# A change to a kernel

A Trainium2 kernel in raw Bass. Each change is traced through the code before it is run; then its result is given, and at the end why.

## The inputs

The reference program's inputs, by name, type and shape:

~~~text
L0_attn_x: float32 [8, 1024, 256]
L0_attn_Wg: float32 [384, 256]
L0_attn_Wi: float32 [384, 256]
L0_attn_conv_w: float32 [384, 1, 4]
L0_attn_conv_b: float32 [384]
L0_attn_lru_Wi: float32 [384, 384]
L0_attn_lru_bi: float32 [384]
L0_attn_lru_Wg: float32 [384, 384]
L0_attn_lru_bg: float32 [384]
L0_attn_lam: float32 [384]
L0_attn_Wo: float32 [256, 384]
L0_ffn_W_r: float32 [256, 256]
L0_ffn_W_k: float32 [256, 256]
L0_ffn_W_v: float32 [256, 256]
L0_ffn_mu_r: float32 [256]
L0_ffn_mu_k: float32 [256]
~~~

## The kernel

This version passes the check below. Parts that the changes do not touch are left out, as marked.

~~~python
from contextlib import ExitStack
import concourse.bass as bass
from concourse import mybir
ALU = mybir.AluOpType
ACT = mybir.ActivationFunctionType
F32 = mybir.dt.float32
F32R = mybir.dt.float32r
P = 128
T = 512
TT = T // P
TAPS = 4
HALO = TAPS - 1
EPS = 1e-5
PARTS = 2
PT = T // PARTS
WARM_UP = 22
BIAS_STEPS = 3
SETUP_STEPS = 21
def param_columns(D, H):
    kd, kh = D // P, H // P
    at, out = 0, {}
    for name, n in (("conv_w", kh * TAPS), ("conv_b", kh), ("bi", kh), ("bg", kh), ("lam", kh),
# ... lines 23 to 34 left out
def hawk_rwkv_block(nc: bass.Bass, x: bass.AP, weights: bass.AP, params: bass.AP, out: bass.AP, D, H):
    NTOK = x.shape[0]
    GROUPS = NTOK // T
    SEQS = GROUPS // 2
    KD, KH = D // P, H // P
    PCOL, _ = param_columns(D, H)
    WCOL, WTOTAL = weight_columns(D, H)
    assert T == 512 and KD == 2 and KH == 3 and GROUPS % 2 == 0 and WTOTAL == 4 * KH * T
    x_groups = x.rearrange("(g j p) d -> g p j d", p=P, j=TT)
    out_groups = out.rearrange("(g j p) d -> g p j d", p=P, j=TT)
    with ExitStack() as ctx:
        def sb(name, shape, dt=F32):
            return ctx.enter_context(nc.sbuf_tensor(name, shape, dt))
        def sem(name):
            return ctx.enter_context(nc.semaphore(name))
        def sems(name, n):
            return [sem(f"{name}{k}") for k in range(n)]
        psA = ctx.enter_context(nc.psum_tensor("psA", [P, KH, T], F32))
        psB = ctx.enter_context(nc.psum_tensor("psB", [P, KH, T], F32))
        psC = ctx.enter_context(nc.psum_tensor("psC", [P, KD, T], F32))
        psV = psA[:, 0:KD, :].rearrange("p a (b d) -> p (a b) d", d=D)
        psCt = psC[:, :, :].rearrange("p a (b d) -> p (a b) d", d=D)
        w_hi = sb("w_hi", [P, WTOTAL], F32R)
        w_lo = sb("w_lo", [P, WTOTAL], F32R)
        par = sb("par", [P, params.shape[1]])
# ... lines 60 to 62 left out
        half_c = sb("half_c", [P, KH])
        full_c = sb("full_c", [P, KH])
        sp = sb("sp", [P, 8, KH])
        beta_bias = sb("beta_bias", [P, 1])
        minus_half = sb("minus_half", [P, TT])
        x_in = [sb(f"x_in{k}", [P, TT, D]) for k in range(2)]
# ... lines 69 to 73 left out
        tanh_r = sb("tanh_r", [P, TT, D])
        acc = [sb(f"acc{k}", [P, TT, D]) for k in range(2)]
# ... lines 76 to 85 left out
        ksq_hi = sb("ksq_hi", [P, KD, T], F32R)
        ksq_lo = sb("ksq_lo", [P, KD, T], F32R)
# ... lines 88 to 91 left out
        hb = [sb(f"hb{k}", [P, KH, T]) for k in range(2)]
        a2 = sb("a2", [P, KH, T])
        alpha = sb("alpha", [P, KH, T])
        z = [sb(f"z{k}", [P, KH, T]) for k in range(2)]
        z_hi = sb("z_hi", [P, KH, T], F32R)
        z_lo = sb("z_lo", [P, KH, T], F32R)
        h_last = sb("h_last", [P, KH])
        stage = [z[0], z[1], hb[0], hb[1]]
        SLAB = KH * T
        W_V_COLUMNS = (WCOL["W_v"][0], WCOL["W_v"][0] + WCOL["W_v"][1] * WCOL["W_v"][2])
        def scaled_parts(lo, hi):
            a, b = W_V_COLUMNS
            return [(lo, a, 1.0), (a, b, 0.5), (b, hi, 1.0)] if lo < a < b < hi else [(lo, hi, 1.0)]
        def pcol(name, k=0, n=1):
            at = PCOL[name][0]
            return par[:, at + k:at + k + n]
        def weight(tile, name, k, a, b):
            at, _, n = WCOL[name]
            return tile[:, at + k * n + a:at + k * n + b]
        w_loaded = sems("w_loaded", 4)
        p_loaded = sem("p_loaded")
        w_hi_ready = sem("w_hi_ready")
        w_lo_ready = sems("w_lo_ready", 4)
        w_v_lo_ready = sem("w_v_lo_ready")
        setup_dve = sem("setup_dve")
        setup_act = sem("setup_act")
        setup_pool = sem("setup_pool")
        x_first = sems("x_first", TT)
        x_loaded = sems("x_loaded", 2)
        out_stored = sems("out_stored", 2)
        stats_ready = sem("stats_ready")
# ... lines 123 to 156 left out
        rg_taken = sems("rg_taken", KH)
        alpha_ready = sem("alpha_ready")
# ... lines 159 to 163 left out
        z_ready = sem("z_ready")
        z_hi_ready = sem("z_hi_ready")
        z_lo_ready = sem("z_lo_ready")
        v_ready = sem("v_ready")
        v_taken = sem("v_taken")
        resid_added = sem("resid_added")
        o_ready = sem("o_ready")
        out_ready = sem("out_ready")
        end_beta = sem("end_beta")
        end_xb = sem("end_xb")
        end_h = sem("end_h")
        end_z = sem("end_z")
        end_z_hi = sem("end_z_hi")
        end_z_lo = sem("end_z_lo")
        end_o = sem("end_o")
        end_out = sem("end_out")
        end_stored = sem("end_stored")
        def for_all_groups(eng, step):
            step(0, 0, 0, 0, False)
            step(1, 0, 1, 1, False)
            with eng.Fori(1, SEQS - 1) as seq:
                step(seq * 2, seq, 0, 2, False)
                step(seq * 2 + 1, seq, 1, 2, False)
            step(GROUPS - 2, SEQS - 1, 0, 2, False)
            step(GROUPS - 1, SEQS - 1, 1, 2, True)
        block = ctx.enter_context(nc.Block())
        @block.sync
        def _(sp_eng):
            def load_x(g, odd):
                sp_eng.dma_start(x_in[odd][:, :, :],
                                 x_groups[bass.ds(g, 1)].rearrange("g p j d -> (g p) j d")
                                 ).then_inc(x_loaded[odd], 16)
            def store(g, odd):
                sp_eng.wait_ge(out_ready, g + 1)
                sp_eng.dma_start(out_groups[bass.ds(g, 1)].rearrange("g p j d -> (g p) j d"),
                                 acc[odd][:, :, :]).then_inc(out_stored[odd], 16)
            for j in range(TT):
                sp_eng.dma_start(x_in[0][:, j, :], x[j * P:(j + 1) * P, :]).then_inc(x_first[j], 16)
            for k in range(4):
                sp_eng.dma_start(stage[k][:, :, :].rearrange("p a b -> p (a b)"),
                                 weights[:, k * SLAB:(k + 1) * SLAB]).then_inc(w_loaded[k], 16)
            load_x(1, 1)
            def step(g, seq, odd, ago, last):
                if not (isinstance(g, int) and g + 2 >= GROUPS):
                    sp_eng.wait_ge(resid_added, g + 1)
                    load_x(g + 2, odd)
                if ago:
                    store(g - 1, 1 - odd)
            for_all_groups(sp_eng, step)
            for n in range(PARTS):
                sp_eng.wait_ge(end_out, n + 1)
                tiles = slice(n * TT // PARTS, (n + 1) * TT // PARTS)
                sp_eng.dma_start(out_groups[GROUPS - 1][:, tiles, :], acc[1][:, tiles, :]).then_inc(end_stored, 16)
            sp_eng.wait_ge(out_stored[0], 16 * SEQS)
            sp_eng.wait_ge(out_stored[1], 16 * (SEQS - 1))
            sp_eng.wait_ge(end_stored, 16 * PARTS)
        @block.tensor
        def _(pe):
            def product(dst, name, m, rhs_hi, rhs_lo, lo_sem, count):
                _, K, _ = WCOL[name]
# ... lines 224 to 227 left out
                if lo_sem is not None:
                    pe.wait_ge(lo_sem, count)
                for k in range(K):
                    mm = nc.tensor.matmul(dst, weight(w_hi, name, k, a, b), rhs_lo[:, k, :],
                                          start=False, stop=(k == K - 1))
                return mm
            def product_by_token(dst, name, lhs_hi, lhs_lo, tiles=range(TT)):
                _, K, n = WCOL[name]
                for j in tiles:
                    t = slice(j * P, (j + 1) * P)
                    for k in range(K):
                        nc.tensor.matmul(dst[:, j, :], lhs_hi[:, k, t], weight(w_hi, name, k, 0, n),
                                         start=(k == 0), stop=False)
                        nc.tensor.matmul(dst[:, j, :], lhs_hi[:, k, t], weight(w_lo, name, k, 0, n),
                                         start=False, stop=False)
                    for k in range(K):
                        mm = nc.tensor.matmul(dst[:, j, :], lhs_lo[:, k, t], weight(w_hi, name, k, 0, n),
                                              start=False, stop=(k == K - 1))
                return mm
            def transpose_input(g, first):
                if not first:
                    pe.wait_ge(xn_ready, g)
                    pe.wait_ge(r_taken, g)
                for j in range(TT):
                    if first:
                        pe.wait_ge(xn_first[j], 1)
                    for k in range(KD):
                        mm = nc.tensor.transpose(psC[:, k, j * P:(j + 1) * P], xn[:, j, k * P:(k + 1) * P],
                                                 ident[:, :])
                mm.then_inc(xt_ready, 1)
            def project(g):
                pe.wait_ge(z_hi_ready, g + 1)
                pe.wait_ge(z_lo_ready, g + 1)
                product_by_token(psCt, "Wo", z_hi, z_lo).then_inc(o_ready, 1)
# ... lines 262 to 264 left out
            transpose_input(0, True)
            def step(g, seq, odd, ago, last):
                if not ago:
                    pe.wait_ge(w_lo_ready[0], 1)
                pe.wait_ge(xt_hi_ready, g + 1)
                if ago:
                    pe.wait_ge(v_taken, g)
                    pe.wait_ge(ig_taken[KH - 1], g)
                for c in range(KH):
                    product(psA[:, c, :], "Wi", c, xt_hi, xt_lo, xt_lo_ready if c == 0 else None, g + 1
                            ).then_inc(u_ready[c], 1)
                pe.wait_ge(xk_hi_ready, g + 1)
                if ago >= 2:
                    pe.wait_ge(out_ready, g - 1)
                for c in range(KD):
                    mm = product(psC[:, c, :], "W_k", c, xk_hi, xk_lo, xk_lo_ready if c == 0 else None, g + 1)
                mm.then_inc(k_ready, 1)
                if not ago:
                    pe.wait_ge(w_lo_ready[1], 1)
                if ago:
                    pe.wait_ge(rg_taken[KH - 1], g)
                for c in range(KH):
                    mm = product(psB[:, c, :], "Wg", c, xt_hi, xt_lo, None, 0)
                mm.then_inc(gate_ready, 1)
                pe.wait_ge(xr_hi_ready, g + 1)
                pe.wait_ge(xr_lo_ready, g + 1)
                pe.wait_ge(k_taken, g + 1)
                product_by_token(psCt, "W_r", xr_hi, xr_lo).then_inc(r_ready, 1)
                if not ago:
                    pe.wait_ge(w_lo_ready[2], 1)
                for c in range(KH):
                    pe.wait_ge(y_hi_ready[c], g + 1)
                    pe.wait_ge(u_taken[c], g + 1)
                for c in range(KH):
                    product(psA[:, c, :], "lru_Wi", c, y_hi, y_lo, y_lo_ready if c == 0 else None, g + 1
                            ).then_inc(ig_ready[c], 1)
                if not last:
                    transpose_input(g + 1, False)
                if not ago:
                    pe.wait_ge(w_lo_ready[3], 1)
                pe.wait_ge(gate_taken, g + 1)
                for c in range(KH):
                    product(psB[:, c, :], "lru_Wg", c, y_hi, y_lo, None, 0).then_inc(rg_ready[c], 1)
                if not ago:
                    pe.wait_ge(w_v_lo_ready, 1)
                pe.wait_ge(ksq_lo_ready, g + 1)
                pe.wait_ge(ig_taken[KD - 1], g + 1)
                product_by_token(psV, "W_v", ksq_hi, ksq_lo).then_inc(v_ready, 1)
                if ago:
                    if last:
                        pe.wait_ge(r_taken, g + 1)
                    else:
                        pe.wait_ge(xt_taken, g + 2)
                    project(g - 1)
            for_all_groups(pe, step)
            pe.wait_ge(out_ready, GROUPS - 1)
            for n in range(PARTS):
                pe.wait_ge(end_z_hi, n + 1)
                pe.wait_ge(end_z_lo, n + 1)
                product_by_token(psCt, "Wo", z_hi, z_lo, range(n * TT // PARTS, (n + 1) * TT // PARTS)
                                 ).then_inc(end_o, 1)
        @block.scalar
        def _(act):
            def round_weights(k):
                act.wait_ge(w_loaded[k], 16)
                lo, hi = k * SLAB, (k + 1) * SLAB
                raw = stage[k][:, :, :].rearrange("p a b -> p (a b)")
                for a, b, scale in scaled_parts(lo, hi):
                    last = nc.scalar.activation(w_hi[:, a:b], raw[:, a - lo:b - lo], ACT.Copy, scale=scale)
                last.then_inc(w_hi_ready, 1)
            act.dma_start(par[:, :], params).then_inc(p_loaded, 16)
            act.wait_ge(setup_dve, 1)
            nc.scalar.activation(sp[:, 1, :], sp[:, 0, :], ACT.Exp).then_inc(setup_act, 1)
            round_weights(0)
            def take_transposed(g, first):
# ... lines 340 to 357 left out
            def step(g, seq, odd, ago, last):
# ... lines 359 to 370 left out
                nc.scalar.activation(ksq[:, :, :], psC[:, :, :], ACT.Relu).then_inc(k_taken, 1)
                act.wait_ge(k_taken, g + 1)
                if ago:
                    act.wait_ge(v_ready, g)
                nc.scalar.activation(ksq_hi[:, :, :], ksq[:, :, :], ACT.Square)
                nc.scalar.activation(ksq[:, :, :], ksq[:, :, :], ACT.Square).then_inc(ksq_ready, 1)
                act.wait_ge(gate_ready, g + 1)
                if not ago:
                    act.wait_ge(w_lo_ready[0], 1)
                elif ago >= 2:
                    act.wait_ge(z_lo_ready, g - 1)
                else:
                    act.wait_ge(w_lo_ready[1], 1)
                nc.scalar.activation(z[odd][:, :, :], psB[:, :, :], ACT.Gelu).then_inc(gate_taken, 1)
                act.wait_ge(r_ready, g + 1)
                if ago:
                    act.wait_ge(v_taken, g)
                nc.scalar.activation(tanh_r[:, :, :], psCt, ACT.Tanh, scale=0.5).then_inc(r_taken, 1)
                if ago >= 2:
                    act.wait_ge(z_ready, g - 1)
                elif ago:
                    act.wait_ge(w_lo_ready[3], 1)
                    act.wait_ge(w_v_lo_ready, 1)
                else:
# ... lines 395 to 406 left out
                for c in range(KH):
                    act.wait_ge(rg_ready[c], g + 1)
                    nc.scalar.activation(a2[:, c, :], psB[:, c, :], ACT.Tanh, scale=0.5,
                                         bias=half_bg[:, c:c + 1]).then_inc(rg_taken[c], 1)
                    act.wait_ge(rg_taken[c], g + 1)
                    nc.scalar.activation(alpha[:, c, :], a2[:, c, :], ACT.Exp, scale=half_c[:, c:c + 1],
                                         bias=half_c[:, c:c + 1])
                    e = nc.scalar.activation(a2[:, c, :], a2[:, c, :], ACT.Exp, scale=full_c[:, c:c + 1],
                                             bias=full_c[:, c:c + 1])
                e.then_inc(alpha_ready, 1)
                if not last:
                    make_beta(g)
            act.wait_ge(setup_dve, BIAS_STEPS)
            act.wait_ge(setup_pool, 4)
            for_all_groups(act, step)
            act.wait_ge(alpha_ready, GROUPS)
            for n in range(PARTS):
                t = slice(n * PT, (n + 1) * PT)
                nc.scalar.activation(a2[:, :, t], a2[:, :, t], ACT.Sqrt, bias=beta_bias[:, 0:1],
                                     scale=-0.25 * (1 - 2.0 ** -24)).then_inc(end_beta, 1)
            act.wait_ge(o_ready, GROUPS - 1)
            for n in range(PARTS):
                t = slice(n * PT, (n + 1) * PT)
                act.wait_ge(end_z, n + 1)
                nc.scalar.activation(z_hi[:, :, t], z[1][:, :, t], ACT.Copy).then_inc(end_z_hi, 1)
        @block.vector
        def _(dve):
            done = [0]
            def after(ins):
                done[0] += 1
                ins.then_inc(setup_dve, 1)
                dve.wait_ge(setup_dve, done[0])
            V = nc.vector
            def stats_of(g, seq, odd, first=False):
                if not first:
                    dve.wait_ge(x_loaded[odd], (seq + odd) * 16)
                for j in range(TT):
                    if first:
                        dve.wait_ge(x_first[j], 16)
                    e = V.bn_stats(stats[:, j, :], x_in[odd][:, j, :])
                e.then_inc(stats_ready, 1)
            def aggregate(g):
                for j in range(TT):
                    e = V.bn_aggr(mean_var[:, j, :], stats[:, j, :])
                e.then_inc(mean_ready, 1)
                dve.wait_ge(mean_ready, g + 1)
                V.tensor_scalar(var_eps[:, :], mean_var[:, :, 1], EPS, None, ALU.add).then_inc(vareps_ready, 1)
# ... lines 454 to 471 left out
                    V.tensor_copy(u[:, :, 0:HALO], u[:, :, T:T + HALO]).then_inc(u_halo, 1)
                else:
                    V.memset(u[:, :, 0:HALO], 0.0).then_inc(u_halo, 1)
            def mix(g, odd, first):
                dve.wait_ge(xt_taken, g + 1)
                V.tensor_tensor(xt_lo[:, :, :], xt[:, :, 1:1 + T], xt_hi[:, :, :].bitcast(F32), ALU.subtract
                                ).then_inc(xt_lo_ready, 1)
                if not first:
                    dve.wait_ge(xr_lo_ready, g)
                V.tensor_tensor(xr[:, :, :], xt[:, :, 1:1 + T], xt[:, :, 0:T], ALU.subtract).then_inc(diff_ready, 1)
                dve.wait_ge(diff_ready, g + 1)
                if not first:
                    dve.wait_ge(xk_lo_ready, g)
                for k in range(KD):
                    V.scalar_tensor_tensor(out=xk[:, k, :], in0=xr[:, k, :], scalar=pcol("mu_k", k),
                                           in1=xt[:, k, 0:T], op0=ALU.mult, op1=ALU.add).then_inc(xk_ready[k], 1)
                for k in range(KD):
                    V.scalar_tensor_tensor(out=xr[:, k, :], in0=xr[:, k, :], scalar=pcol("mu_r", k),
                                           in1=xt[:, k, 0:T], op0=ALU.mult, op1=ALU.add).then_inc(xr_ready[k], 1)
                if not first:
                    dve.wait_ge(k_ready, g)
                    dve.wait_ge(r_ready, g)
                for k in range(KD):
                    dve.wait_ge(xk_ready[k], g + 1)
                V.tensor_copy(xk_hi[:, :, :], xk[:, :, :]).then_inc(xk_hi_ready, 1)
                if first:
                    dve.wait_ge(xk_hi_ready, 1)
                    V.tensor_tensor(xk_lo[:, :, :], xk[:, :, :], xk_hi[:, :, :].bitcast(F32), ALU.subtract
                                    ).then_inc(xk_lo_ready, 1)
                for k in range(KD):
                    dve.wait_ge(xr_ready[k], g + 1)
                V.tensor_copy(xr_hi[:, :, :], xr[:, :, :]).then_inc(xr_hi_ready, 1)
                set_xt_halo(1 - odd)
# ... lines 505 to 517 left out
            def recur(g, seq, odd):
# ... lines 519 to 529 left out
                V.tensor_tensor(z[odd][:, :, :], z[odd][:, :, :], hb[odd][:, :, :], ALU.mult).then_inc(z_ready, 1)
            def finish(g, odd):
                dve.wait_ge(o_ready, g + 1)
                dve.wait_ge(resid_added, g + 1)
                V.tensor_tensor(acc[odd][:, :, :], psCt, acc[odd][:, :, :], ALU.add).then_inc(out_ready, 1)
            def derive_decay():
                dve.wait_ge(setup_act, 1)
                after(V.tensor_scalar(sp[:, 2, :], sp[:, 1, :], 2.0, None, ALU.add))
                after(V.reciprocal(sp[:, 3, :], sp[:, 2, :]))
                after(V.tensor_tensor(sp[:, 4, :], sp[:, 1, :], sp[:, 3, :], ALU.mult))
                after(V.tensor_tensor(sp[:, 5, :], sp[:, 4, :], sp[:, 4, :], ALU.mult))
                TERMS = 9
                after(V.tensor_scalar(sp[:, 6, :], sp[:, 5, :], 1.0 / (2 * TERMS + 1), None, ALU.mult))
                for n in range(TERMS - 1, 0, -1):
                    after(V.scalar_tensor_tensor(out=sp[:, 6, :], in0=sp[:, 6, :], scalar=1.0 / (2 * n + 1),
                                                 in1=sp[:, 5, :], op0=ALU.add, op1=ALU.mult))
                after(V.scalar_tensor_tensor(out=sp[:, 7, :], in0=sp[:, 6, :], scalar=1.0, in1=sp[:, 4, :],
                                             op0=ALU.add, op1=ALU.mult))
                after(V.tensor_scalar(sp[:, 6, :], lam, 0.0, None, ALU.max))
                after(V.scalar_tensor_tensor(out=sp[:, 2, :], in0=sp[:, 7, :], scalar=2.0, in1=sp[:, 6, :],
                                             op0=ALU.mult, op1=ALU.add))
                after(V.tensor_scalar(half_c[:, :], sp[:, 2, :], -4.0, None, ALU.mult))
                after(V.tensor_scalar(full_c[:, :], sp[:, 2, :], -8.0, None, ALU.mult))
                assert done[0] == SETUP_STEPS
            def split_weights(k, a, b, scale, ready):
                dve.wait_ge(w_hi_ready, k + 1)
                raw = stage[k][:, :, :].rearrange("p a b -> p (a b)")
                V.scalar_tensor_tensor(out=w_lo[:, a:b], in0=raw[:, a - k * SLAB:b - k * SLAB], scalar=scale,
                                       in1=w_hi[:, a:b].bitcast(F32), op0=ALU.mult, op1=ALU.subtract
                                       ).then_inc(ready, 1)
            set_xt_halo(0)
            set_u_halo(0)
            dve.wait_ge(p_loaded, 16)
            lam = pcol("lam", 0, KH)
            after(V.scalar_tensor_tensor(out=sp[:, 0, :], in0=lam, scalar=-1.0, in1=lam, op0=ALU.mult, op1=ALU.min))
            after(V.tensor_scalar(half_bi[:, :], pcol("bi", 0, KH), 0.5, None, ALU.mult))
            after(V.tensor_scalar(half_bg[:, :], pcol("bg", 0, KH), 0.5, None, ALU.mult))
            assert done[0] == BIAS_STEPS
            stats_of(0, 0, 0, first=True)
            dve.wait_ge(stats_ready, 1)
            aggregate(0)
            normalise(0, 0, True)
            split_weights(0, 0, SLAB, 1.0, w_lo_ready[0])
            mix(0, 0, True)
            def step(g, seq, odd, ago, last):
                convolve_tap(g, 2)
                if ago and not last:
                    stats_of(g + 1, seq + odd, 1 - odd)
                convolve_tap(g, 1)
                convolve_tap(g, 0)
                if ago:
                    dve.wait_ge(rg_ready[KH - 1], g)
                for c in range(KH):
                    dve.wait_ge(conv_tap[0][c], g + 1)
                    V.tensor_copy(y_hi[:, c, :], y[:, c, :]).then_inc(y_hi_ready[c], 1)
                if ago and not last:
                    dve.wait_ge(stats_ready, g + 2)
                for c in range(KH):
                    dve.wait_ge(y_hi_ready[c], g + 1)
                    e = V.tensor_tensor(y_lo[:, c, :], y[:, c, :], y_hi[:, c, :].bitcast(F32), ALU.subtract)
                e.then_inc(y_lo_ready, 1)
                if not ago:
                    split_weights(3, *W_V_COLUMNS, 0.5, w_v_lo_ready)
                    stats_of(g + 1, seq + odd, 1 - odd)
                    dve.wait_ge(stats_ready, g + 2)
                if not last:
                    set_u_halo(1 - odd)
                    aggregate(g + 1)
                if ago:
                    gate_input(g - 1, 1 - odd)
                if not last:
                    normalise(g + 1, 1 - odd, False)
                if ago:
                    recur(g - 1, seq + (odd - 1), 1 - odd)
                else:
                    derive_decay()
                dve.wait_ge(ig_taken[KH - 1], g + 1)
                V.scalar_tensor_tensor(out=hb[odd][:, :, :], in0=hb[odd][:, :, :], scalar=1.0, in1=y[:, :, :],
                                       op0=ALU.add, op1=ALU.mult).then_inc(iy_ready, 1)
                if not last:
                    mix(g + 1, 1 - odd, False)
                dve.wait_ge(v_ready, g + 1)
                dve.wait_ge(r_taken, g + 1)
                if ago >= 2:
                    dve.wait_ge(out_stored[odd], seq * 16)
                V.scalar_tensor_tensor(out=acc[odd][:, :, :], in0=tanh_r[:, :, :], scalar=1.0, in1=psV,
                                       op0=ALU.add, op1=ALU.mult).then_inc(v_taken, 1)
                if ago and not last:
                    finish(g - 1, 1 - odd)
            for_all_groups(dve, step)
            dve.wait_ge(h_last_ready, SEQS)
            dve.wait_ge(iy_ready, GROUPS)
            dve.wait_ge(gate_taken, GROUPS)
            for n in range(PARTS):
                t = slice(n * PT, (n + 1) * PT)
                dve.wait_ge(end_beta, n + 1)
                V.tensor_tensor(hb[1][:, :, t], hb[1][:, :, t], a2[:, :, t], ALU.mult).then_inc(end_xb, 1)
                dve.wait_ge(end_xb, n + 1)
                for c in range(KH):
                    before = hb[1][:, c, n * PT - 1:n * PT] if n else h_last[:, c:c + 1]
                    e = V.tensor_tensor_scan(hb[1][:, c, t], alpha[:, c, t], hb[1][:, c, t], before,
                                             ALU.mult, ALU.add)
                e.then_inc(end_h, 1)
                dve.wait_ge(end_h, n + 1)
                V.tensor_tensor(z[1][:, :, t], z[1][:, :, t], hb[1][:, :, t], ALU.mult).then_inc(end_z, 1)
                if n == 0:
                    finish(GROUPS - 2, 0)
            dve.wait_ge(resid_added, GROUPS)
            for n in range(PARTS):
                tiles = slice(n * TT // PARTS, (n + 1) * TT // PARTS)
                dve.wait_ge(end_o, n + 1)
                V.tensor_tensor(acc[1][:, tiles, :], psCt[:, tiles, :], acc[1][:, tiles, :], ALU.add
                                ).then_inc(end_out, 1)
        @block.gpsimd
        def _(pool):
            G = nc.gpsimd
# ... lines 646 to 664 left out
            def split_xr(g, first):
                pool.wait_ge(xr_hi_ready, g + 1)
                if not first:
                    pool.wait_ge(r_ready, g)
                G.tensor_tensor(xr_lo[:, :, :], xr[:, :, :], xr_hi[:, :, :].bitcast(F32), ALU.subtract
                                ).then_inc(xr_lo_ready, 1)
            def split_z(g, odd, first):
                pool.wait_ge(z_hi_ready, g + 1)
                if not first:
                    pool.wait_ge(o_ready, g)
                G.tensor_tensor(z_lo[:, :, :], z[odd][:, :, :], z_hi[:, :, :].bitcast(F32), ALU.subtract
                                ).then_inc(z_lo_ready, 1)
            inverse_std(0, True)
            for k in (1, 2, 3):
                pool.wait_ge(w_hi_ready, k + 1)
                lo, hi = k * SLAB, (k + 1) * SLAB
                raw = stage[k][:, :, :].rearrange("p a b -> p (a b)")
                for a, b, scale in scaled_parts(lo, hi):
                    if scale == 1.0:
                        e = G.tensor_tensor(w_lo[:, a:b], raw[:, a - lo:b - lo], w_hi[:, a:b].bitcast(F32),
                                            ALU.subtract)
                e.then_inc(w_lo_ready[k], 1)
                if k == 1:
                    split_xr(0, True)
            def step(g, seq, odd, ago, last):
                if not last:
                    inverse_std(g + 1, False)
                pool.wait_ge(ksq_ready, g + 1)
                G.tensor_tensor(ksq_lo[:, :, :], ksq[:, :, :], ksq_hi[:, :, :].bitcast(F32), ALU.subtract
                                ).then_inc(ksq_lo_ready, 1)
                if ago:
                    split_z(g - 1, 1 - odd, ago < 2)
                if not last:
                    split_xk(g + 1, False)
                pool.wait_ge(v_taken, g + 1)
                G.tensor_tensor(acc[odd][:, :, :], acc[odd][:, :, :], x_in[odd][:, :, :], ALU.add
                                ).then_inc(resid_added, 1)
                if not last:
                    split_xr(g + 1, False)
            for_all_groups(pool, step)
            pool.wait_ge(o_ready, GROUPS - 1)
            for n in range(PARTS):
                t = slice(n * PT, (n + 1) * PT)
                pool.wait_ge(end_z_hi, n + 1)
                G.tensor_tensor(z_lo[:, :, t], z[1][:, :, t], z_hi[:, :, t].bitcast(F32), ALU.subtract
                                ).then_inc(end_z_lo, 1)
def kernel(L0_attn_x, L0_attn_Wg, L0_attn_Wi, L0_attn_conv_w, L0_attn_conv_b, L0_attn_lru_Wi, L0_attn_lru_bi,
           L0_attn_lru_Wg, L0_attn_lru_bg, L0_attn_lam, L0_attn_Wo, L0_ffn_W_r, L0_ffn_W_k, L0_ffn_W_v,
# ... lines 713 to 717 left out
    B, S, D = x.shape
    H = np.asarray(L0_attn_Wg).shape[0]
# ... lines 720 to 722 left out
    def by_channel(v, n):
        return np.asarray(v).reshape(-1, P, n).transpose(1, 0, 2).reshape(P, -1)
# ... lines 725 to 737 left out
    args = [nc.dram_tensor(n, a.shape, mybir.dt.from_np(a.dtype), kind="ExternalInput").ap()
            for n, a in arrays.items()]
    args.append(nc.dram_tensor("out", (B * S, D), F32, kind="ExternalOutput").ap())
# ... lines 741 to 744 left out
~~~

## The check

Each version is built for the chip and then run in the instruction-level simulator with its race detector on. The run must end, and the outputs must be finite and agree with the reference within bounds. A version can fail by a data race, a semaphore race, a deadlock, NaN or inf, wrong values, a read of memory that it has not written, or a refusal by the build. The simulator fills memory that was never written with NaN and refuses most reads of bytes that still belong to an earlier tile. The race detector takes semaphore waits and drains, with what follows from them, as order. Queue order serves between TensorE's matmuls and transposes, except in the row-tile case below; on another engine it does not order a compute instruction's write after an earlier compute instruction's read, whatever the distance. It also counts as data races, when nothing orders them, two engines on one PSUM bank and 32-partition quadrant, reads included; two matmuls from different row tiles of one tiling mode into one bank and quadrant; and two Pool instructions in which different Q7 cores both read or both write the same 16 partitions, the cores being counted from each operand's start partition. A wait on an engine's compute instruction covers its earlier compute instructions. Most reads of SBUF or PSUM bytes last written under another tensor's name are refused, padding included.

## Change 1, to the kernel above

~~~diff
--- before.py
+++ after.py
@@ -8,12 +8,13 @@
 P = 128
 T = 512
 TT = T // P
+HALF = TT // 2
 TAPS = 4
 HALO = TAPS - 1
 EPS = 1e-5
-PARTS = 2
-PT = T // PARTS
+END_TILES = (0, 1, 2, 3, 4)
 WARM_UP = 22
+LOG1P_TERMS = 9
 BIAS_STEPS = 3
 SETUP_STEPS = 21
 def param_columns(D, H):
@@ -53,6 +54,8 @@
         psB = ctx.enter_context(nc.psum_tensor("psB", [P, KH, T], F32))
         psC = ctx.enter_context(nc.psum_tensor("psC", [P, KD, T], F32))
         psV = psA[:, 0:KD, :].rearrange("p a (b d) -> p (a b) d", d=D)
+        end_psum = [bank.rearrange("p (b d) -> p b d", d=D)
+                    for bank in (psB[:, 0, :], psB[:, 1, :], psB[:, 2, :], psA[:, 2, :])]
         psCt = psC[:, :, :].rearrange("p a (b d) -> p (a b) d", d=D)
         w_hi = sb("w_hi", [P, WTOTAL], F32R)
         w_lo = sb("w_lo", [P, WTOTAL], F32R)
@@ -98,6 +101,7 @@
         h_last = sb("h_last", [P, KH])
         stage = [z[0], z[1], hb[0], hb[1]]
         SLAB = KH * T
+        WI_END = WCOL["W_k"][0]
         W_V_COLUMNS = (WCOL["W_v"][0], WCOL["W_v"][0] + WCOL["W_v"][1] * WCOL["W_v"][2])
         def scaled_parts(lo, hi):
             a, b = W_V_COLUMNS
@@ -110,13 +114,15 @@
             return tile[:, at + k * n + a:at + k * n + b]
         w_loaded = sems("w_loaded", 4)
         p_loaded = sem("p_loaded")
+        wi_hi_ready = sem("wi_hi_ready")
+        wi_lo_ready = sem("wi_lo_ready")
         w_hi_ready = sem("w_hi_ready")
         w_lo_ready = sems("w_lo_ready", 4)
         w_v_lo_ready = sem("w_v_lo_ready")
         setup_dve = sem("setup_dve")
         setup_act = sem("setup_act")
         setup_pool = sem("setup_pool")
-        x_first = sems("x_first", TT)
+        x_first = sems("x_first", 2)
         x_loaded = sems("x_loaded", 2)
         out_stored = sems("out_stored", 2)
         stats_ready = sem("stats_ready")
@@ -164,11 +170,13 @@
         z_ready = sem("z_ready")
         z_hi_ready = sem("z_hi_ready")
         z_lo_ready = sem("z_lo_ready")
-        v_ready = sem("v_ready")
-        v_taken = sem("v_taken")
+        v_ready = sems("v_ready", 2)
+        v_taken = sems("v_taken", 2)
         resid_added = sem("resid_added")
         o_ready = sem("o_ready")
         out_ready = sem("out_ready")
+        end_alpha = sem("end_alpha")
+        end_a2 = sem("end_a2")
         end_beta = sem("end_beta")
         end_xb = sem("end_xb")
         end_h = sem("end_h")
@@ -186,6 +194,9 @@
                 step(seq * 2 + 1, seq, 1, 2, False)
             step(GROUPS - 2, SEQS - 1, 0, 2, False)
             step(GROUPS - 1, SEQS - 1, 1, 2, True)
+        part_tiles = [slice(a, b) for a, b in zip(END_TILES, END_TILES[1:])]
+        part_tokens = [slice(t.start * P, t.stop * P) for t in part_tiles]
+        PARTS = len(part_tiles)
         block = ctx.enter_context(nc.Block())
         @block.sync
         def _(sp_eng):
@@ -197,8 +208,9 @@
                 sp_eng.wait_ge(out_ready, g + 1)
                 sp_eng.dma_start(out_groups[bass.ds(g, 1)].rearrange("g p j d -> (g p) j d"),
                                  acc[odd][:, :, :]).then_inc(out_stored[odd], 16)
-            for j in range(TT):
-                sp_eng.dma_start(x_in[0][:, j, :], x[j * P:(j + 1) * P, :]).then_inc(x_first[j], 16)
+            for n in range(2):
+                sp_eng.dma_start(x_in[0][:, n * HALF:(n + 1) * HALF, :],
+                                 x_groups[0][:, n * HALF:(n + 1) * HALF, :]).then_inc(x_first[n], 16)
             for k in range(4):
                 sp_eng.dma_start(stage[k][:, :, :].rearrange("p a b -> p (a b)"),
                                  weights[:, k * SLAB:(k + 1) * SLAB]).then_inc(w_loaded[k], 16)
@@ -210,9 +222,8 @@
                 if ago:
                     store(g - 1, 1 - odd)
             for_all_groups(sp_eng, step)
-            for n in range(PARTS):
+            for n, tiles in enumerate(part_tiles):
                 sp_eng.wait_ge(end_out, n + 1)
-                tiles = slice(n * TT // PARTS, (n + 1) * TT // PARTS)
                 sp_eng.dma_start(out_groups[GROUPS - 1][:, tiles, :], acc[1][:, tiles, :]).then_inc(end_stored, 16)
             sp_eng.wait_ge(out_stored[0], 16 * SEQS)
             sp_eng.wait_ge(out_stored[1], 16 * (SEQS - 1))
@@ -231,17 +242,19 @@
                     mm = nc.tensor.matmul(dst, weight(w_hi, name, k, a, b), rhs_lo[:, k, :],
                                           start=False, stop=(k == K - 1))
                 return mm
-            def product_by_token(dst, name, lhs_hi, lhs_lo, tiles=range(TT)):
+            def product_by_token(dst, name, lhs_hi, lhs_lo, tiles=range(TT), lo_sem=None, count=0):
                 _, K, n = WCOL[name]
-                for j in tiles:
+                for i, j in enumerate(tiles):
                     t = slice(j * P, (j + 1) * P)
                     for k in range(K):
-                        nc.tensor.matmul(dst[:, j, :], lhs_hi[:, k, t], weight(w_hi, name, k, 0, n),
+                        nc.tensor.matmul(dst[:, i, :], lhs_hi[:, k, t], weight(w_hi, name, k, 0, n),
                                          start=(k == 0), stop=False)
-                        nc.tensor.matmul(dst[:, j, :], lhs_hi[:, k, t], weight(w_lo, name, k, 0, n),
+                        nc.tensor.matmul(dst[:, i, :], lhs_hi[:, k, t], weight(w_lo, name, k, 0, n),
                                          start=False, stop=False)
+                    if lo_sem is not None:
+                        pe.wait_ge(lo_sem, count)
                     for k in range(K):
-                        mm = nc.tensor.matmul(dst[:, j, :], lhs_lo[:, k, t], weight(w_hi, name, k, 0, n),
+                        mm = nc.tensor.matmul(dst[:, i, :], lhs_lo[:, k, t], weight(w_hi, name, k, 0, n),
                                               start=False, stop=(k == K - 1))
                 return mm
             def transpose_input(g, first):
@@ -265,14 +278,17 @@
             transpose_input(0, True)
             def step(g, seq, odd, ago, last):
                 if not ago:
-                    pe.wait_ge(w_lo_ready[0], 1)
+                    pe.wait_ge(wi_lo_ready, 1)
                 pe.wait_ge(xt_hi_ready, g + 1)
                 if ago:
-                    pe.wait_ge(v_taken, g)
                     pe.wait_ge(ig_taken[KH - 1], g)
                 for c in range(KH):
+                    if ago and c < 2:
+                        pe.wait_ge(v_taken[c], g)
                     product(psA[:, c, :], "Wi", c, xt_hi, xt_lo, xt_lo_ready if c == 0 else None, g + 1
                             ).then_inc(u_ready[c], 1)
+                if not ago:
+                    pe.wait_ge(w_lo_ready[0], 1)
                 pe.wait_ge(xk_hi_ready, g + 1)
                 if ago >= 2:
                     pe.wait_ge(out_ready, g - 1)
@@ -309,7 +325,10 @@
                     pe.wait_ge(w_v_lo_ready, 1)
                 pe.wait_ge(ksq_lo_ready, g + 1)
                 pe.wait_ge(ig_taken[KD - 1], g + 1)
-                product_by_token(psV, "W_v", ksq_hi, ksq_lo).then_inc(v_ready, 1)
+                for n in range(2):
+                    product_by_token(psV[:, n * HALF:(n + 1) * HALF, :], "W_v", ksq_hi, ksq_lo,
+                                     range(n * HALF, (n + 1) * HALF)
+                                     ).then_inc(v_ready[n], 1)
                 if ago:
                     if last:
                         pe.wait_ge(r_taken, g + 1)
@@ -317,11 +336,10 @@
                         pe.wait_ge(xt_taken, g + 2)
                     project(g - 1)
             for_all_groups(pe, step)
-            pe.wait_ge(out_ready, GROUPS - 1)
-            for n in range(PARTS):
+            pe.wait_ge(rg_taken[KH - 1], GROUPS)
+            for n, tiles in enumerate(part_tiles):
                 pe.wait_ge(end_z_hi, n + 1)
-                pe.wait_ge(end_z_lo, n + 1)
-                product_by_token(psCt, "Wo", z_hi, z_lo, range(n * TT // PARTS, (n + 1) * TT // PARTS)
+                product_by_token(end_psum[n], "Wo", z_hi, z_lo, range(tiles.start, tiles.stop), end_z_lo, n + 1
                                  ).then_inc(end_o, 1)
         @block.scalar
         def _(act):
@@ -329,8 +347,12 @@
                 act.wait_ge(w_loaded[k], 16)
                 lo, hi = k * SLAB, (k + 1) * SLAB
                 raw = stage[k][:, :, :].rearrange("p a b -> p (a b)")
+                if k == 0:
+                    nc.scalar.activation(w_hi[:, 0:WI_END], raw[:, 0:WI_END], ACT.Copy).then_inc(wi_hi_ready, 1)
+                    lo = WI_END
                 for a, b, scale in scaled_parts(lo, hi):
-                    last = nc.scalar.activation(w_hi[:, a:b], raw[:, a - lo:b - lo], ACT.Copy, scale=scale)
+                    last = nc.scalar.activation(w_hi[:, a:b], raw[:, a - k * SLAB:b - k * SLAB], ACT.Copy,
+                                                scale=scale)
                 last.then_inc(w_hi_ready, 1)
             act.dma_start(par[:, :], params).then_inc(p_loaded, 16)
             act.wait_ge(setup_dve, 1)
@@ -371,11 +393,12 @@
                 nc.scalar.activation(ksq[:, :, :], psC[:, :, :], ACT.Relu).then_inc(k_taken, 1)
                 act.wait_ge(k_taken, g + 1)
                 if ago:
-                    act.wait_ge(v_ready, g)
+                    act.wait_ge(v_ready[1], g)
                 nc.scalar.activation(ksq_hi[:, :, :], ksq[:, :, :], ACT.Square)
                 nc.scalar.activation(ksq[:, :, :], ksq[:, :, :], ACT.Square).then_inc(ksq_ready, 1)
                 act.wait_ge(gate_ready, g + 1)
                 if not ago:
+                    act.wait_ge(wi_lo_ready, 1)
                     act.wait_ge(w_lo_ready[0], 1)
                 elif ago >= 2:
                     act.wait_ge(z_lo_ready, g - 1)
@@ -384,7 +407,7 @@
                 nc.scalar.activation(z[odd][:, :, :], psB[:, :, :], ACT.Gelu).then_inc(gate_taken, 1)
                 act.wait_ge(r_ready, g + 1)
                 if ago:
-                    act.wait_ge(v_taken, g)
+                    act.wait_ge(v_taken[1], g)
                 nc.scalar.activation(tanh_r[:, :, :], psCt, ACT.Tanh, scale=0.5).then_inc(r_taken, 1)
                 if ago >= 2:
                     act.wait_ge(z_ready, g - 1)
@@ -409,24 +432,25 @@
                     nc.scalar.activation(a2[:, c, :], psB[:, c, :], ACT.Tanh, scale=0.5,
                                          bias=half_bg[:, c:c + 1]).then_inc(rg_taken[c], 1)
                     act.wait_ge(rg_taken[c], g + 1)
-                    nc.scalar.activation(alpha[:, c, :], a2[:, c, :], ACT.Exp, scale=half_c[:, c:c + 1],
-                                         bias=half_c[:, c:c + 1])
-                    e = nc.scalar.activation(a2[:, c, :], a2[:, c, :], ACT.Exp, scale=full_c[:, c:c + 1],
-                                             bias=full_c[:, c:c + 1])
-                e.then_inc(alpha_ready, 1)
+                    e = nc.scalar.activation(alpha[:, c, :], a2[:, c, :], ACT.Exp, scale=half_c[:, c:c + 1],
+                                             bias=half_c[:, c:c + 1])
+                    if last:
+                        e.then_inc(end_alpha, 1)
+                    else:
+                        e = nc.scalar.activation(a2[:, c, :], a2[:, c, :], ACT.Exp, scale=full_c[:, c:c + 1],
+                                                 bias=full_c[:, c:c + 1])
                 if not last:
+                    e.then_inc(alpha_ready, 1)
                     make_beta(g)
             act.wait_ge(setup_dve, BIAS_STEPS)
             act.wait_ge(setup_pool, 4)
             for_all_groups(act, step)
-            act.wait_ge(alpha_ready, GROUPS)
-            for n in range(PARTS):
-                t = slice(n * PT, (n + 1) * PT)
+            act.wait_ge(end_a2, KH)
+            for t in part_tokens:
                 nc.scalar.activation(a2[:, :, t], a2[:, :, t], ACT.Sqrt, bias=beta_bias[:, 0:1],
                                      scale=-0.25 * (1 - 2.0 ** -24)).then_inc(end_beta, 1)
             act.wait_ge(o_ready, GROUPS - 1)
-            for n in range(PARTS):
-                t = slice(n * PT, (n + 1) * PT)
+            for n, t in enumerate(part_tokens):
                 act.wait_ge(end_z, n + 1)
                 nc.scalar.activation(z_hi[:, :, t], z[1][:, :, t], ACT.Copy).then_inc(end_z_hi, 1)
         @block.vector
@@ -441,8 +465,8 @@
                 if not first:
                     dve.wait_ge(x_loaded[odd], (seq + odd) * 16)
                 for j in range(TT):
-                    if first:
-                        dve.wait_ge(x_first[j], 16)
+                    if first and j % HALF == 0:
+                        dve.wait_ge(x_first[j // HALF], 16)
                     e = V.bn_stats(stats[:, j, :], x_in[odd][:, j, :])
                 e.then_inc(stats_ready, 1)
             def aggregate(g):
@@ -472,13 +496,14 @@
                     V.tensor_copy(u[:, :, 0:HALO], u[:, :, T:T + HALO]).then_inc(u_halo, 1)
                 else:
                     V.memset(u[:, :, 0:HALO], 0.0).then_inc(u_halo, 1)
-            def mix(g, odd, first):
+            def begin_mix(g, first):
                 dve.wait_ge(xt_taken, g + 1)
                 V.tensor_tensor(xt_lo[:, :, :], xt[:, :, 1:1 + T], xt_hi[:, :, :].bitcast(F32), ALU.subtract
                                 ).then_inc(xt_lo_ready, 1)
                 if not first:
                     dve.wait_ge(xr_lo_ready, g)
                 V.tensor_tensor(xr[:, :, :], xt[:, :, 1:1 + T], xt[:, :, 0:T], ALU.subtract).then_inc(diff_ready, 1)
+            def mix(g, odd, first):
                 dve.wait_ge(diff_ready, g + 1)
                 if not first:
                     dve.wait_ge(xk_lo_ready, g)
@@ -532,17 +557,21 @@
                 dve.wait_ge(o_ready, g + 1)
                 dve.wait_ge(resid_added, g + 1)
                 V.tensor_tensor(acc[odd][:, :, :], psCt, acc[odd][:, :, :], ALU.add).then_inc(out_ready, 1)
-            def derive_decay():
+            def log1p_terms(lo, hi):
+                for n in range(hi, lo - 1, -1):
+                    if n == LOG1P_TERMS:
+                        after(V.tensor_scalar(sp[:, 6, :], sp[:, 5, :], 1.0 / (2 * n + 1), None, ALU.mult))
+                    else:
+                        after(V.scalar_tensor_tensor(out=sp[:, 6, :], in0=sp[:, 6, :], scalar=1.0 / (2 * n + 1),
+                                                     in1=sp[:, 5, :], op0=ALU.add, op1=ALU.mult))
+            def begin_decay():
                 dve.wait_ge(setup_act, 1)
                 after(V.tensor_scalar(sp[:, 2, :], sp[:, 1, :], 2.0, None, ALU.add))
                 after(V.reciprocal(sp[:, 3, :], sp[:, 2, :]))
                 after(V.tensor_tensor(sp[:, 4, :], sp[:, 1, :], sp[:, 3, :], ALU.mult))
                 after(V.tensor_tensor(sp[:, 5, :], sp[:, 4, :], sp[:, 4, :], ALU.mult))
-                TERMS = 9
-                after(V.tensor_scalar(sp[:, 6, :], sp[:, 5, :], 1.0 / (2 * TERMS + 1), None, ALU.mult))
-                for n in range(TERMS - 1, 0, -1):
-                    after(V.scalar_tensor_tensor(out=sp[:, 6, :], in0=sp[:, 6, :], scalar=1.0 / (2 * n + 1),
-                                                 in1=sp[:, 5, :], op0=ALU.add, op1=ALU.mult))
+            def end_decay():
+                log1p_terms(1, LOG1P_TERMS)
                 after(V.scalar_tensor_tensor(out=sp[:, 7, :], in0=sp[:, 6, :], scalar=1.0, in1=sp[:, 4, :],
                                              op0=ALU.add, op1=ALU.mult))
                 after(V.tensor_scalar(sp[:, 6, :], lam, 0.0, None, ALU.max))
@@ -552,7 +581,6 @@
                 after(V.tensor_scalar(full_c[:, :], sp[:, 2, :], -8.0, None, ALU.mult))
                 assert done[0] == SETUP_STEPS
             def split_weights(k, a, b, scale, ready):
-                dve.wait_ge(w_hi_ready, k + 1)
                 raw = stage[k][:, :, :].rearrange("p a b -> p (a b)")
                 V.scalar_tensor_tensor(out=w_lo[:, a:b], in0=raw[:, a - k * SLAB:b - k * SLAB], scalar=scale,
                                        in1=w_hi[:, a:b].bitcast(F32), op0=ALU.mult, op1=ALU.subtract
@@ -562,14 +590,17 @@
             dve.wait_ge(p_loaded, 16)
             lam = pcol("lam", 0, KH)
             after(V.scalar_tensor_tensor(out=sp[:, 0, :], in0=lam, scalar=-1.0, in1=lam, op0=ALU.mult, op1=ALU.min))
+            stats_of(0, 0, 0, first=True)
+            dve.wait_ge(stats_ready, 1)
+            aggregate(0)
             after(V.tensor_scalar(half_bi[:, :], pcol("bi", 0, KH), 0.5, None, ALU.mult))
             after(V.tensor_scalar(half_bg[:, :], pcol("bg", 0, KH), 0.5, None, ALU.mult))
             assert done[0] == BIAS_STEPS
-            stats_of(0, 0, 0, first=True)
-            dve.wait_ge(stats_ready, 1)
-            aggregate(0)
+            begin_decay()
             normalise(0, 0, True)
-            split_weights(0, 0, SLAB, 1.0, w_lo_ready[0])
+            dve.wait_ge(wi_hi_ready, 1)
+            split_weights(0, 0, WI_END, 1.0, wi_lo_ready)
+            begin_mix(0, True)
             mix(0, 0, True)
             def step(g, seq, odd, ago, last):
                 convolve_tap(g, 2)
@@ -589,6 +620,7 @@
                     e = V.tensor_tensor(y_lo[:, c, :], y[:, c, :], y_hi[:, c, :].bitcast(F32), ALU.subtract)
                 e.then_inc(y_lo_ready, 1)
                 if not ago:
+                    dve.wait_ge(w_hi_ready, 4)
                     split_weights(3, *W_V_COLUMNS, 0.5, w_v_lo_ready)
                     stats_of(g + 1, seq + odd, 1 - odd)
                     dve.wait_ge(stats_ready, g + 2)
@@ -602,43 +634,52 @@
                 if ago:
                     recur(g - 1, seq + (odd - 1), 1 - odd)
                 else:
-                    derive_decay()
+                    end_decay()
                 dve.wait_ge(ig_taken[KH - 1], g + 1)
                 V.scalar_tensor_tensor(out=hb[odd][:, :, :], in0=hb[odd][:, :, :], scalar=1.0, in1=y[:, :, :],
                                        op0=ALU.add, op1=ALU.mult).then_inc(iy_ready, 1)
-                if not last:
-                    mix(g + 1, 1 - odd, False)
-                dve.wait_ge(v_ready, g + 1)
+                if last:
+                    for c in range(KH):
+                        dve.wait_ge(end_alpha, c + 1)
+                        V.tensor_tensor(a2[:, c, :], alpha[:, c, :], alpha[:, c, :], ALU.mult).then_inc(end_a2, 1)
+                else:
+                    begin_mix(g + 1, False)
+                    if ago:
+                        mix(g + 1, 1 - odd, False)
                 dve.wait_ge(r_taken, g + 1)
                 if ago >= 2:
                     dve.wait_ge(out_stored[odd], seq * 16)
-                V.scalar_tensor_tensor(out=acc[odd][:, :, :], in0=tanh_r[:, :, :], scalar=1.0, in1=psV,
-                                       op0=ALU.add, op1=ALU.mult).then_inc(v_taken, 1)
-                if ago and not last:
+                for n in range(2):
+                    tiles = slice(n * HALF, (n + 1) * HALF)
+                    dve.wait_ge(v_ready[n], g + 1)
+                    V.scalar_tensor_tensor(out=acc[odd][:, tiles, :], in0=tanh_r[:, tiles, :], scalar=1.0,
+                                           in1=psV[:, tiles, :], op0=ALU.add, op1=ALU.mult
+                                           ).then_inc(v_taken[n], 1)
+                if not ago:
+                    mix(g + 1, 1 - odd, False)
+                elif not last:
                     finish(g - 1, 1 - odd)
             for_all_groups(dve, step)
             dve.wait_ge(h_last_ready, SEQS)
             dve.wait_ge(iy_ready, GROUPS)
             dve.wait_ge(gate_taken, GROUPS)
-            for n in range(PARTS):
-                t = slice(n * PT, (n + 1) * PT)
+            for n, t in enumerate(part_tokens):
                 dve.wait_ge(end_beta, n + 1)
                 V.tensor_tensor(hb[1][:, :, t], hb[1][:, :, t], a2[:, :, t], ALU.mult).then_inc(end_xb, 1)
                 dve.wait_ge(end_xb, n + 1)
                 for c in range(KH):
-                    before = hb[1][:, c, n * PT - 1:n * PT] if n else h_last[:, c:c + 1]
+                    before = hb[1][:, c, t.start - 1:t.start] if n else h_last[:, c:c + 1]
                     e = V.tensor_tensor_scan(hb[1][:, c, t], alpha[:, c, t], hb[1][:, c, t], before,
                                              ALU.mult, ALU.add)
                 e.then_inc(end_h, 1)
                 dve.wait_ge(end_h, n + 1)
                 V.tensor_tensor(z[1][:, :, t], z[1][:, :, t], hb[1][:, :, t], ALU.mult).then_inc(end_z, 1)
-                if n == 0:
-                    finish(GROUPS - 2, 0)
+            finish(GROUPS - 2, 0)
             dve.wait_ge(resid_added, GROUPS)
-            for n in range(PARTS):
-                tiles = slice(n * TT // PARTS, (n + 1) * TT // PARTS)
+            for n, tiles in enumerate(part_tiles):
                 dve.wait_ge(end_o, n + 1)
-                V.tensor_tensor(acc[1][:, tiles, :], psCt[:, tiles, :], acc[1][:, tiles, :], ALU.add
+                V.tensor_tensor(acc[1][:, tiles, :], end_psum[n][:, 0:tiles.stop - tiles.start, :],
+                                acc[1][:, tiles, :], ALU.add
                                 ).then_inc(end_out, 1)
         @block.gpsimd
         def _(pool):
@@ -675,14 +716,13 @@
                 G.tensor_tensor(z_lo[:, :, :], z[odd][:, :, :], z_hi[:, :, :].bitcast(F32), ALU.subtract
                                 ).then_inc(z_lo_ready, 1)
             inverse_std(0, True)
-            for k in (1, 2, 3):
+            for k in range(4):
                 pool.wait_ge(w_hi_ready, k + 1)
-                lo, hi = k * SLAB, (k + 1) * SLAB
                 raw = stage[k][:, :, :].rearrange("p a b -> p (a b)")
-                for a, b, scale in scaled_parts(lo, hi):
+                for a, b, scale in scaled_parts(k * SLAB if k else WI_END, (k + 1) * SLAB):
                     if scale == 1.0:
-                        e = G.tensor_tensor(w_lo[:, a:b], raw[:, a - lo:b - lo], w_hi[:, a:b].bitcast(F32),
-                                            ALU.subtract)
+                        e = G.tensor_tensor(w_lo[:, a:b], raw[:, a - k * SLAB:b - k * SLAB],
+                                            w_hi[:, a:b].bitcast(F32), ALU.subtract)
                 e.then_inc(w_lo_ready[k], 1)
                 if k == 1:
                     split_xr(0, True)
@@ -696,15 +736,14 @@
                     split_z(g - 1, 1 - odd, ago < 2)
                 if not last:
                     split_xk(g + 1, False)
-                pool.wait_ge(v_taken, g + 1)
+                pool.wait_ge(v_taken[1], g + 1)
                 G.tensor_tensor(acc[odd][:, :, :], acc[odd][:, :, :], x_in[odd][:, :, :], ALU.add
                                 ).then_inc(resid_added, 1)
                 if not last:
                     split_xr(g + 1, False)
             for_all_groups(pool, step)
             pool.wait_ge(o_ready, GROUPS - 1)
-            for n in range(PARTS):
-                t = slice(n * PT, (n + 1) * PT)
+            for n, t in enumerate(part_tokens):
                 pool.wait_ge(end_z_hi, n + 1)
                 G.tensor_tensor(z_lo[:, :, t], z[1][:, :, t], z_hi[:, :, t].bitcast(F32), ALU.subtract
                                 ).then_inc(end_z_lo, 1)
~~~

### Trace

1. The diff in order.
- Constants: HALF=2, END_TILES gives four one-tile parts, and PT is dropped.
- `end_psum` is four views: psB banks 0, 1, 2 and psA bank 2.
- WI_END splits slab 0. New semaphores are `wi_hi_ready`, `wi_lo_ready`, `end_alpha`, `end_a2`. `v_ready` and `v_taken` become pairs, and `x_first` shrinks to 2.
- SP loads group 0 in two halves and stores the end in four parts.
- PE: `product_by_token` indexes dst by i and may wait on a lo semaphore. Wi waits on `wi_lo_ready` and per-bank `v_taken`. W_v is issued in halves. The end products go to `end_psum`.
- ACT: slab 0 is rounded in two pieces. The last group omits the a2 Exp.
- DVE: the prologue is reordered, mix and decay are split, and W_lo of Wi alone is done here. Last a2 = alpha*alpha. acc is formed in halves, and `finish(GROUPS - 2, 0)` moves later.
- Pool: splits the rest of slab 0 and waits on `v_taken[1]`.
Left-out parts, among them weight_columns, make_beta, recur, take_transposed and ACT lines 395-406, are not guessed at.

2. Input halves. For n=0, tiles 0 and 1 arrive with `x_first[0]`; n=1 covers 2 and 3. `stats_of` waits at j=0 and j=2 for 16, each semaphore having one DMA. The Trainium skill's DMA page says only the full 16 means all data landed, and that is the value waited for. Shapes are [128,2,256] on both sides.

3. Setup counts. sp0 gives 1, half_bi 2, half_bg 3, so the BIAS_STEPS assertion holds. `begin_decay` adds 4 for 7. `end_decay` adds 9 (n=9 to 1), then 1+1+1+2, reaching 21, the asserted value. Could `begin_decay` deadlock on `setup_act`? ACT's Exp needs only `setup_dve` 1, which DVE issued before any of this. Each decay step ends in a wait inside `after`, so the gap between the halves loses no order.

4. Slab 0 weights. The assertion total is 4*3*512=6144, equal to the eight matrices' 768+512+768+512+1152+1152+512+768. The column order itself is in a left-out line; the new code relies on Wi lying in 0:WI_END, here 768 if it is first. ACT writes w_hi 0:WI_END and increments `wi_hi_ready`, DVE waits 1, writes w_lo 0:WI_END and increments `wi_lo_ready`. PE's wait on that covers both pieces by transitivity. ACT then writes WI_END:1536 with `raw[:, a - k * SLAB:...]`, offset from 0 even though `lo` changed. Pool waits `w_hi_ready` 1 and writes the same columns of w_lo. PE's `w_lo_ready[0]` wait stands before W_k. Every w_lo column has exactly one writer.

5. Staging reuse: z[0] is stage[0], now read by ACT, DVE and Pool. ACT's first Gelu into z[0] waits both `wi_lo_ready` and `w_lo_ready[0]`. The removed wait in `split_weights` is replaced at both calls: `wi_hi_ready` 1 and `w_hi_ready` 4. Slab 3 has parts with scale 1.0, 0.5, 1.0; Pool skips the middle one, DVE writes it, and ACT's group 1 path still waits for `w_lo_ready[3]` and `w_v_lo_ready`.

6. W_v halves. psV tiles 0 and 1 occupy psA bank 0, tiles 2 and 3 bank 1. With n=1, dst i=0,1 and lhs j=2,3 agree. PE may write bank 1 while DVE reads bank 0; the Trainium skill's PSUM page makes collisions a matter of bank and quadrant, so separate banks are clean. For the next Wi, c=0 waits `v_taken[0]` g, c=1 waits `v_taken[1]` g, c=2 relies on `ig_taken[2]` g. For g=1 that is value 1 each, and in the loop both counters rise once per group. Does `product_by_token` break an accumulation? Tile 0 of a bank ends all its K matmuls before tile 1's start clears the bits, so no sum is open.

7. Other users of the pairs. ACT overwrites ksq_hi after `v_ready[1]` g, which covers the first half on PE. ACT overwrites tanh_r after `v_taken[1]` g, covering the first DVE half. Pool adds to acc after `v_taken[1]`. Where `ago >= 2`, DVE writes acc only after the `out_stored` wait, which stands before both halves.

8. Group 0 order: is there a cycle now that mix(1) follows v? DVE needs v_ready, so PE needs `ksq_lo_ready` 1, `ig_taken` and the weights. Pool emits ksq_lo before `split_xk(1)`, the step that presumably consumes mix(1)'s xk_hi. PE's transpose of group 1 needs xn and `r_taken`, not mix(1). After v, mix(1) runs, and Pool proceeds. begin_mix(1) needs `xr_lo_ready` 1, given by Pool's split_xr(0) in the prologue after slab 1. Pool's added slab 0 work waits only on ACT's first rounding. No printed wait closes a cycle.
A middle trip g=2 keeps begin_mix, mix, v, finish(1) in the old order.

9. Last a2. ACT's alpha Exp reads a2[:,c] and increments `end_alpha` to c+1; DVE waits that before writing a2[:,c], so the read is finished. DVE gives `end_a2` 3, ACT waits KH=3, then Sqrt in place on each token slice. DVE's multiply waits `end_beta` n+1. `alpha_ready` now ends at GROUPS-1; the printed wait for GROUPS is removed. Value: full_c is twice half_c, so Exp(full) equals alpha squared. At tanh=-1 the exponent is 0, alpha is 1, and the Sqrt scale keeps its 1-2^-24 margin. DVE reaches these multiplies before v, but ACT's rg work depends on PE's rg products, which precede W_v.

10. End products. PE waits `rg_taken[KH - 1]` GROUPS, ACT's last psB read, and this covers earlier ig_taken reads of psA bank 2. Each part writes only i=0 in its own bank, columns 0:256, start at k=0. DVE reads `[:, 0:1, :]` of bank n after `end_o` n+1 while PE is in another bank. The old `out_ready` wait protected psC; PE no longer writes psC there, so the late `finish` may read it freely.

11. z_hi and z_lo overwrites still wait `o_ready` GROUPS-1, issued by project(GROUPS-2). Parts then touch disjoint tokens. PE waits `end_z_hi` n+1 and, before lo matmuls, `end_z_lo` n+1. The scan seed `t.start - 1` is column 127, 255, 383, completed by the previous `end_h` wait. SP waits `out_ready` GROUPS-1 inside its last step; DVE's finish does not depend on SP's part stores, so it arrives. The final 16*4=64 matches four DMAs.

12. Operands: Pool sees SBUF only, and each DVE instruction has at most one PSUM input. SBUF is unchanged; semaphores grow by 4.

13. Forecast: no printed line yields a fault. The riskiest new access is the end product into psB and psA bank 2, closed by `pe.wait_ge(rg_taken[KH - 1], GROUPS)`; next is DVE's overwrite of a2, closed by `end_alpha`. Remaining doubt rests in left-out lines. A pass is expected.

Verdict before the run: it passes the check (chance of passing: 83 in 100).

### Result

The version passed the check.

## Why change 1 passed

A near version failed with a data race:

~~~text
PsumBankConflict: PSUM bank conflict (core 0): DVE READ(psB) and the earlier PE WRITE(psB) both use PSUM bank 3, partitions 0-31, and nothing orders them: the earlier instruction is PE instruction #3108 and engine DVE is only synchronized with PE instructions through #3099.
Prior Instruction I-1474 :  PE Matmult out=[dt.float32@psB_set+256:[[1536, 128], [1, 256]]] in=[dt.float32r@w_hi_set+5888:[[6144, 128], [1, 256]], dt.float32r@z_lo_set+1152:[[1536, 128], [1, 128]]] start_tensor_calc=False stop_tensor_calc=True tile_size=(128, 128) tile_position=(0, 0)  update:S[end_o]++1
[cut]
~~~

From that version to this one (the hunks that bear on the fault; one other is left out):

~~~diff
--- before.py
+++ after.py
@@ -55,5 +55,6 @@
         psC = ctx.enter_context(nc.psum_tensor("psC", [P, KD, T], F32))
         psV = psA[:, 0:KD, :].rearrange("p a (b d) -> p (a b) d", d=D)
-        psBt = psB[:, 0:KD, :].rearrange("p a (b d) -> p (a b) d", d=D)
+        end_psum = [bank.rearrange("p (b d) -> p b d", d=D)
+                    for bank in (psB[:, 0, :], psB[:, 1, :], psB[:, 2, :], psA[:, 2, :])]
         psCt = psC[:, :, :].rearrange("p a (b d) -> p (a b) d", d=D)
         w_hi = sb("w_hi", [P, WTOTAL], F32R)
@@ -244,15 +245,15 @@
             def product_by_token(dst, name, lhs_hi, lhs_lo, tiles=range(TT), lo_sem=None, count=0):
                 _, K, n = WCOL[name]
-                for j in tiles:
+                for i, j in enumerate(tiles):
                     t = slice(j * P, (j + 1) * P)
                     for k in range(K):
-                        nc.tensor.matmul(dst[:, j, :], lhs_hi[:, k, t], weight(w_hi, name, k, 0, n),
+                        nc.tensor.matmul(dst[:, i, :], lhs_hi[:, k, t], weight(w_hi, name, k, 0, n),
                                          start=(k == 0), stop=False)
-                        nc.tensor.matmul(dst[:, j, :], lhs_hi[:, k, t], weight(w_lo, name, k, 0, n),
+                        nc.tensor.matmul(dst[:, i, :], lhs_hi[:, k, t], weight(w_lo, name, k, 0, n),
                                          start=False, stop=False)
                     if lo_sem is not None:
                         pe.wait_ge(lo_sem, count)
                     for k in range(K):
-                        mm = nc.tensor.matmul(dst[:, j, :], lhs_lo[:, k, t], weight(w_hi, name, k, 0, n),
+                        mm = nc.tensor.matmul(dst[:, i, :], lhs_lo[:, k, t], weight(w_hi, name, k, 0, n),
                                               start=False, stop=(k == K - 1))
                 return mm
@@ -335,8 +337,8 @@
                     project(g - 1)
             for_all_groups(pe, step)
-            pe.wait_ge(rg_taken[KD - 1], GROUPS)
+            pe.wait_ge(rg_taken[KH - 1], GROUPS)
             for n, tiles in enumerate(part_tiles):
                 pe.wait_ge(end_z_hi, n + 1)
-                product_by_token(psBt, "Wo", z_hi, z_lo, range(tiles.start, tiles.stop), end_z_lo, n + 1
+                product_by_token(end_psum[n], "Wo", z_hi, z_lo, range(tiles.start, tiles.stop), end_z_lo, n + 1
                                  ).then_inc(end_o, 1)
         @block.scalar
@@ -677,5 +679,6 @@
             for n, tiles in enumerate(part_tiles):
                 dve.wait_ge(end_o, n + 1)
-                V.tensor_tensor(acc[1][:, tiles, :], psBt[:, tiles, :], acc[1][:, tiles, :], ALU.add
+                V.tensor_tensor(acc[1][:, tiles, :], end_psum[n][:, 0:tiles.stop - tiles.start, :],
+                                acc[1][:, tiles, :], ALU.add
                                 ).then_inc(end_out, 1)
         @block.gpsimd
~~~

The easiest place to break was the end loop. PE is held back only by `pe.wait_ge(end_z_hi, n + 1)` and the `end_z_lo` wait. DVE issues every `end_z` multiply before its first output add. So nothing makes PE's part 1 wait for DVE's read of part 0.

In the near version both parts lay in one bank, because `psBt[:, tiles, :]` puts two 256-column tiles in each 512-column bank. The message names the write at `psB_set+256` with `z_lo_set+1152` (2*512+128), which is part 1, in bank 3. DVE was synchronized only through #3099, nine matmuls before #3108. One part has 3*2+3 = 9 matmuls, so the read is likely part 0's add, which had waited for `end_o` 1.

The passing version gives each part its own bank: `psB[:, 0, :], psB[:, 1, :], psB[:, 2, :], psA[:, 2, :]`. `dst[:, i, :]` starts each at its first tile, and DVE reads `end_psum[n]`. `pe.wait_ge(rg_taken[KH - 1], GROUPS)` puts ACT's last read of psB, its third bank now included, before the first end write.

The deciding rule comes from the message and the Trainium skill's PSUM page: two engines on one bank and quadrant must be ordered, even on disjoint columns. That page measured such overlaps as a hardware error on trn2; this kernel on a chip was not run.

The trace in hindsight. The forecast was right. Step 10 decided it: each part writes only i=0 in its own bank, and DVE reads bank n while PE is in another. 

Some places leaned on unseen lines. Step 4 assumed Wi comes first in the column order. Step 8 guessed what `split_xk` consumes ("presumably"). Step 10 took the `ig_taken` reads of psA bank 2 to be covered by `rg_taken`, though the reader is not printed. The pass settles these for the simulator only. It also settles there the doubts of steps 8 and 9, on a cycle in group 0 and on the a2 overwrite.

To carry over. When a PSUM result is cut into parts so that TensorE can run ahead of the reader, check that no later part's write shares a bank and quadrant with an earlier part's unfinished read, whatever the columns, and that each newly used bank's last reader is waited for.
